# A change to a kernel

A Trainium2 kernel in raw Bass. Each change is traced through the code before it is run; then its result is given, and at the end why.

## The inputs

From the reference program:

~~~python
kernel_name = 'mk_adaln_ffn_d2_seqx_r4_9d0da3'
~~~

The reference program's inputs, by name, type and shape:

~~~text
x: float32 [64, 64, 1024]
cond_128: float32 [64, 128]
fside_S_0: float32 [64]
L0_cond_W0: float32 [128, 128]
L0_cond_b0: float32 [128]
L0_cond_W1: float32 [128, 128]
L0_cond_b1: float32 [128]
L0_cond_W2: float32 [128, 8]
L0_cond_b2: float32 [8]
L0_cond_weight: float32 [8, 64, 64, 1]
L0_cond_bias_k: float32 [8, 64]
L0_ffn_weight: float32 [1024, 1024]
L0_ffn_lora_A: float32 [8, 1024, 16]
L0_ffn_lora_B: float32 [8, 16, 1024]
L0_ffn_gw1: float32 [32, 1024]
L0_ffn_gb1: float32 [32]
L0_ffn_ln_gamma: float32 [32]
L0_ffn_ln_beta: float32 [32]
L0_ffn_gw2: float32 [8, 32]
L0_ffn_gb2: float32 [8]
L1_cond_weight: float32 [64, 16, 9]
L1_cond_c_weight: float32 [64, 128]
L1_ffn_W: float32 [1024, 1024]
L1_ffn_b: float32 [1024]
L1_ffn_Wq: float32 [256, 1024]
L1_ffn_Wk: float32 [256, 1024]
L1_ffn_A: float32 [8, 16, 1024]
L1_ffn_Bm: float32 [8, 1024, 16]
~~~

## The kernel

This version passes the check below. Parts that the changes do not touch are left out, as marked.

~~~python
from contextlib import ExitStack
import numpy as np
import concourse.bass as bass
from concourse import mybir
P = 128
B, C, D = 64, 64, 1024
J = D // P
TILES = B * C // P
E, R = 8, 16
ER = E * R
HG = 32
GRP, GC = 4, 16
TAPS, PAD = 9, 4
KATT, HID, EMB = 8, 128, 128
CAPACITY = int(3.0 * B * C / E)
ALPHA0 = 1.0 / R
LN_EPS = 1e-05
DK = 32
SCALE1 = float(1.0 / np.sqrt(DK))
OUT0 = HG + ER + D
BANK0 = 396
QK = E * DK
BANKS1 = [(0, 320), (320, 640), (640, 1152), (1152, 1664)]
OUT1 = 1664
ROW = ER + D
TMP0, Y0 = HG, HG + ER
END = HG + ROW
AHEAD, XB = 3, 4
SPLIT = BANK0 - HG
COLS0 = [BANK0, BANK0, OUT0 - 2 * BANK0]
S = J
W = P + 1
WS = 3 * P // 2
BG = 2 * GRP
ALU = mybir.AluOpType
ACT = mybir.ActivationFunctionType
# ... lines 37 to 39 left out
X = mybir.AxisListType.X
def program(nc, a, out):
    with ExitStack() as ctx:
        def sb(name, shape, dt=F32):
            return ctx.enter_context(nc.sbuf_tensor(name, shape, dt))
        def psum(name, shape):
            return ctx.enter_context(nc.psum_tensor(name, shape, F32))
        def sem(name):
            return ctx.enter_context(nc.semaphore(name))
        def pair(name):
            return [sem(f"{name}0"), sem(f"{name}1")]
        spill = nc.dram_tensor("spill", (B * C, ROW), F32, kind="Internal").ap()
        cond_rows = nc.dram_tensor("cond_rows", (B, C), F32, kind="Internal").ap()
        x1_round = nc.dram_tensor("x1_round", (2, 2, P, D // 2), F32, kind="Internal").ap()
        def f32(ap):
            return ap.bitcast(F32)
        def positions(u, h):
            return x1_round[u, h].rearrange("(b c) (s i) -> (c s) b i", c=GC, i=P)
        weights = sb("weights", [P, J * OUT1 * 2], F32R)
        w0 = weights[:, 0:3 * J * 2 * BANK0].rearrange("p (k j s n) -> p k j s n", k=3, j=J, s=2)
        w1 = weights[:, :].rearrange("p (j s n) -> p j s n", j=J, s=2)
        lhs_h = sb("lhs_h", [P, 2, J, P], F32R)
        lhs_l = sb("lhs_l", [P, 2, J, P], F32R)
# ... lines 63 to 72 left out
        xo = sb("xo", [P, 2, D])
# ... lines 74 to 81 left out
        lb0_h, lb0_l, lb1_h, lb1_l = (lora_b[:, k * D:(k + 1) * D] for k in range(4))
# ... lines 83 to 125 left out
        hw_h, hw_l = hw_hl[:, 0:P], hw_hl[:, P:2 * P]
# ... lines 127 to 130 left out
        def set_halves(part_of, h, w):
            n = part_of * 6 + h * 3 + w
            return [sets[n][:, 0:P], sets[n][:, P:2 * P]] if n < len(sets) else last_set
# ... lines 134 to 141 left out
        def by_batch(t):
            return isinstance(t, int) and t < 2
        def run_of(t, part_of, b, g):
            g0, flat = [r for r in runs01[t][part_of, b] if r[0] <= g][-1]
            return flat[:, (g - g0) * WS:(g - g0 + 1) * WS]
        def stationary(t, part_of, h, g, w):
            if by_batch(t):
                return run_of(t, part_of, h, g)[:, 64 * w:64 * w + P]
            return set_halves(part_of, h, w)[g]
        def z_blocks(w):
            return z[:, :, :].rearrange("p (b g) w -> p b g w", b=2)[:, :, :, w:w + P - 1:2]
        def tokens_of(t, tokens, h):
            if by_batch(t):
                return tokens[:, :, 64 * h:64 * h + 64]
            return tokens[:, :, :].rearrange("p j (b t) -> p j b t", b=2)[:, :, :, 32 * h:32 * h + 32]
        ps = psum("ps", [P, 8, 512])
        BY0, BM0, BC = (4, 5, 7), (1, 2, 3), (0, 6)
        BM_END = (4, 6)
        BP0, BP1, BQ = (0, 1), (2, 3), (4, 5, 6, 7)
# ... lines 161 to 167 left out
        CPACK = 754
# ... lines 169 to 189 left out
        def banks(name):
            return [sem(f"{name}_{k}") for k in range(3)]
# ... lines 192 to 195 left out
        counted, counts_pe = sem("counted"), sem("counts_pe")
        passed_dve, passed_sp, passed_pool = sem("passed_dve"), sem("passed_sp"), sem("passed_pool")
        passed_act = sem("passed_act")
        tables = sem("tables")
        link_s = sem("dve_link")
        row_in, tmp_in = pair("row_in"), sem("tmp_in")
        gexp, tmpw_ready = sem("gexp"), sem("tmpw_ready")
        tw_t, tw_hi, tw_lo = sem("tw_t"), sem("tw_hi"), sem("tw_lo")
        lora0, x1_ready, xb_ready = sem("lora0"), sem("x1_ready"), sem("xb_ready")
        x1_out, z_in = pair("x1_out"), sem("z_in")
        blank = sem("blank")
        z_hi, z_lo = sem("z_hi"), sem("z_lo")
        conv_done, conv_part, conv_read = sem("conv_done"), sem("conv_part"), sem("conv_read")
        cv_hi, cv_lo = sem("cv_hi"), sem("cv_lo")
        q_done, q_copied, k_done, hw_ready = sem("q_done"), sem("q_copied"), sem("k_done"), sem("hw_ready")
        sm_max, sm_exp = sem("sm_max"), sem("sm_exp")
        hw_t, hw_hi, hw_lo = sem("hw_t"), sem("hw_hi"), sem("hw_lo")
        y_done, y_read, stored = sem("y_done"), sem("y_read"), pair("stored")
        last_stored = pair("last_stored")
        def half_x(t, h):
            return xo[:, t, 512 * h:512 * h + 512].rearrange("p (j t) -> p j t", j=4)
        def later(t, n):
            return not isinstance(t, int) or t >= n
        def tiles(eng, body, head=2, tail=2):
            for t in range(head):
                body(t, t % 2, t // 2)
            with eng.Fori(head // 2, (TILES - tail) // 2) as it:
                for u in range(2):
                    body(it * 2 + u, u, it)
            for t in range(TILES - tail, TILES):
                body(t, t % 2, t // 2)
        def periods(eng, body):
            for t in range(8):
                body(t, t % XB, t // 2)
            with eng.Fori(2, 6) as it:
                for b in range(XB):
                    body(it * XB + b, b, it * 2 + b // 2)
            for t in range(24, TILES - AHEAD):
                body(t, t % XB, t // 2)
        def item(t, k):
            return (k - 1) * AHEAD + t - (TILES - AHEAD)
        def is_end(t, k):
            return isinstance(t, int) and t >= TILES - AHEAD and k > 0
        CATCH_UP = 24
        def routed(t):
            return t + 2 if isinstance(t, int) and t > CATCH_UP else t + 1
        def y_slot(t, k):
            if isinstance(t, int) and k == 0 and t in (1, 2):
                return t
            return (1, 2)[item(t, k) % 2] if is_end(t, k) else k
        def slot_before(t, k):
            if isinstance(t, int) and t < 3 and k == 0:
                return None
            if at(t, 0):
                return 0, k
            if is_end(t, k):
                i = item(t, k)
                return (i + 1, TILES - AHEAD - 1) if i < 2 else (1 + (i - 2) // AHEAD, TILES - AHEAD + (i - 2) % AHEAD)
            return k, t - 1
        def mix_bank(t, k):
            return BM_END[item(t, k) % 2] if is_end(t, k) else BM0[k]
        def row_part(t, u, k):
            lo, hi = BANK0 * k, min(BANK0 * k + BANK0, OUT0)
            return row_last[:, lo - BANK0:hi - BANK0] if at(t, TILES - 1) and k > 0 else row[:, u, lo:hi]
        def tw_bank(t):
            if isinstance(t, int) and t < 2:
                return BP1[t]
            return BQ[2] if at(t, 2) else BQ[1]
        def x1_row(t, u):
            return y01[t] if isinstance(t, int) and t < 2 else row[:, u, Y0:END]
        def at(t, n):
            return isinstance(t, int) and t == n
        def before_end(t, n):
            return not isinstance(t, int) or t + n < TILES
# ... lines 270 to 277 left out
        NCH = len(chunks)
# ... lines 279 to 282 left out
        THIRD = N1 + 1
# ... lines 284 to 286 left out
        before = [{8: [0, 1, 2, 3], 9: [4, 5, 6, 7], 11: [8], N0: [9, 11], N0 + 1: [11]}.get(n) or
                  [m for m in range(n) if where[m] == where[n]][-1:] for n in range(NCH)]
        aside = {4: N_LB0, 5: N_CONV, 6: N_LB1, 7: N1}
        def low_of(n):
            mine = [len(parts_of(m)) for m in range(n + 1) if (m in by_pool) == (n in by_pool)]
            return (stage_lo_pool if n in by_pool else stage_lo), sum(mine)
        def highs(n):
            return sum(len(parts_of(m)) for m in range(n + 1))
        def parts_of(n):
            src, hi, lo = chunks[n]
            if n != THIRD:
                return [(src, staged(n), hi, lo)]
            ends = [0, D, D + C * KATT, OUT1]
            free = [xo[:, 0, :], consts[:, 0:C * KATT], attc[:, :, :].rearrange("p t k -> p (t k)")]
            return [(src[:, a0:a1], to[:, 0:a1 - a0], hi[:, a0:a1], lo[:, a0:a1])
                    for a0, a1, to in zip(ends, ends[1:], free)]
        def staged(n):
            shape = chunks[n][1].shape[1:]
            size = int(np.prod(shape))
            flat = buffers[where[n]][:, 0:size]
            if len(shape) == 1:
                return flat
            return flat.rearrange("p (k n) -> p k n", k=shape[0]) if len(shape) == 2 else \
                flat.rearrange("p (m g n) -> p m g n", m=shape[0], g=shape[1])
        block = ctx.enter_context(nc.Block())
        @block.sync
        def _(sp):
            def chunk(n):
                for m in before[n]:
                    sp.wait_ge(*low_of(m))
                for src, to, _, _ in parts_of(n):
                    sp.dma_start(to, src).then_inc(stage_in[where[n]], 16)
            def load_xt(t, u):
                sp.dma_start(xo[:, u, :], a["xt"][bass.ts(t, P), :]).then_inc(xt_in[u], 16)
            def load_xr0(t, u):
                sp.dma_start(row[:, u, 0:BANK0], a["xr"][bass.ts(t, P), 0:BANK0]).then_inc(xr0_in[u], 16)
            def load_xr12(t, u):
                dst = row_last[:, :] if at(t, TILES - 1) else row[:, u, BANK0:OUT0]
                landed = last_in if at(t, TILES - 1) else xr12_in[u]
                sp.dma_start(dst, a["xr"][bass.ts(t, P), BANK0:OUT0]).then_inc(landed, 16)
            def spill0(t, u):
                sp.dma_start(spill[bass.ts(t, P), 0:SPLIT], row[:, u, HG:BANK0]).then_inc(spilled0[u], 16)
            def spill12(t, u):
                src = row_last[:, :] if at(t, TILES - 1) else row[:, u, BANK0:OUT0]
                sp.dma_start(spill[bass.ts(t, P), SPLIT:ROW], src).then_inc(spilled12[u], 16)
            def load_bias(t, u):
                src = cond_rows.rearrange("b o -> (b o)")[bass.ts(t, P)]
                sp.dma_start(bias_in[:, u, :], src.unsqueeze(0).to_broadcast([P, P])).then_inc(bias_ld[u], 16)
            sp.dma_start(xo[:, 0, 0:512], a["xt"][0:P, 0:512]).then_inc(first_in, 16)
            for n in range(4):
                chunk(n)
            sp.dma_start(xo[:, 0, 512:D], a["xt"][0:P, 512:D]).then_inc(xt_in[0], 16)
            for n in range(4, 8):
                chunk(n)
            sp.dma_start(cbuf[:, 0:CPACK], a["cpack"]).then_inc(cond_in, 16)
            sp.dma_start(xo[:, 1, 0:512], a["xt"][P:2 * P, 0:512]).then_inc(second_in, 16)
            sp.dma_start(xo[:, 1, 512:D], a["xt"][P:2 * P, 512:D]).then_inc(xt_in[1], 16)
            sp.wait_ge(x_lo, 1)
            load_xt(2, 0)
# ... lines 346 to 371 left out
            def counts(*values):
                return [v if isinstance(v, int) else sp.snap(v) for v in values]
            def x1_store(t, u):
                ready = counts(t * 2 + 1, t * 2 + 2)
                src = x1_row(t, u)
                if later(t, 2):
                    loaded_before, = counts(t * 32 - 32)
                    sp.wait_ge(z_in, loaded_before)
                    sp.sem_inc(passed_sp, 1)
                for h in range(2):
                    sp.wait_ge(x1_ready, ready[h])
                    q = slice(512 * h, 512 * h + 512)
                    sp.dma_start(x1_round[u, h], src[:, q]).then_inc(x1_out[h], 16)
            def z_load(t, u):
                out_done, split_before = counts(t * 16 + 16, t * 24)
                if at(t, 0):
                    sp.wait_ge(blank, 1)
                if later(t, 1):
                    sp.wait_ge(z_hi, split_before)
                    sp.wait_ge(z_lo, split_before)
                    sp.sem_inc(passed_sp, 1)
                for h in range(2):
                    sp.wait_ge(x1_out[h], out_done)
                    sp.sem_inc(passed_sp, 1)
                    w = 1 - h
                    sp.dma_start(z[64 * h:64 * h + 64, :, w:w + P], positions(u, h)).then_inc(z_in, 16)
# ... lines 398 to 423 left out
            def load_row(t, u):
                sp.dma_start(row[:, u, HG:END], spill[bass.ts(t, P), :]).then_inc(row_in[u], 16)
            periods(sp, phase_a)
            first_end = TILES - AHEAD
# ... lines 428 to 465 left out
            def next_row(t, u):
                added, left = counts(t * 2 - 2, t * 16 - 16)
                sp.wait_ge(xb_ready, added)
                for h in range(2):
                    sp.wait_ge(x1_out[h], left)
                    sp.sem_inc(passed_sp, 1)
                load_row(t, u)
            def next_bias(t, u):
                read_before, = counts(t * 8 - 8)
                sp.wait_ge(conv_read, read_before)
                sp.sem_inc(passed_sp, 1)
                load_bias(t, u)
            def phase_b(t, u, it):
                if before_end(t, 2):
                    next_bias(t + 2, u)
                    x1_store(t + 2, u)
                if before_end(t, 3):
                    next_row(t + 3, 1 - u)
                if before_end(t, 2):
                    z_load(t + 2, u)
                if at(t, TILES - 1):
                    for h in range(2):
                        sp.wait_ge(y_read, t * 2 + h + 1)
                        q = slice(512 * h, 512 * h + 512)
                        sp.dma_start(out[bass.ts(t, P), q], xo[:, u, q]).then_inc(last_stored[h], 16)
                    return
                twice, = counts(t * 2 + 2)
                sp.wait_ge(y_read, twice)
                sp.sem_inc(passed_sp, 1)
                sp.dma_start(out[bass.ts(t, P), :], xo[:, u, :]).then_inc(stored[u], 16)
            tiles(sp, phase_b, tail=4)
            for u in range(2):
                sp.wait_ge(stored[u], (TILES // 2 - u) * 16)
                sp.wait_ge(last_stored[u], 16)
        @block.gpsimd
        def _(pool):
            pool.memset(f32(ones[:, :]), 1.0).then_inc(zeroed, 1)
            pool.memset(eps[:, :], LN_EPS).then_inc(zeroed, 1)
            pool.memset(f32(mix_hl[:, :, :, :]), 0.0).then_inc(zeroed, 1)
            pool.memset(count[:, :], 0.0).then_inc(zeroed, 1)
            def mix_product(t):
                if later(t, 1):
                    pool.wait_ge(mix_ready, t * 2)
                    pool.sem_inc(passed_pool, 1)
                coef = attc[:, bass.ds(t, 1), :].to_broadcast([P, C, KATT])
                pool.tensor_tensor(mixw[:, :, :], attw[:, :, :], coef, ALU.mult).then_inc(mix_terms, 1)
            def row_init0(t, u, it):
                pool.wait_ge(biased0, t + 1)
                pool.wait_ge(xr0_in[u], it * 16 + 16)
                dst = row[:, u, 0:BANK0]
                pool.tensor_tensor(dst, dst, biased[:, 0:BANK0], ALU.add).then_inc(row_ready0, 1)
            def row_init12(t, u, it):
                pool.wait_ge(biased12, t + 1)
                if at(t, TILES - 1):
                    pool.wait_ge(last_in, 16)
                else:
                    pool.wait_ge(xr12_in[u], it * 16 + 16)
                dst = row_last[:, :] if at(t, TILES - 1) else row[:, u, BANK0:OUT0]
                pool.tensor_tensor(dst, dst, biased[:, BANK0:OUT0], ALU.add).then_inc(row_ready12, 1)
            def split_lo(n):
                pool.wait_ge(stage_hi, highs(n))
                _, hi, lo = chunks[n]
                pool.tensor_tensor(lo, staged(n), f32(hi), ALU.subtract).then_inc(stage_lo_pool, 1)
            pool.wait_ge(consts_in, 16)
            pool.wait_ge(attc_ready, 1)
# ... lines 531 to 534 left out
            def phase_a(t, b, it):
                u = b % 2
                if before_end(t, 4):
                    mix_product(t + 4)
                row_init12(t + 1, 1 - u, it + u)
                if before_end(t, 3):
                    row_init0(t + 3, 1 - u, it + 1 + u)
                if isinstance(t, int) and t in aside:
                    split_lo(aside[t])
                if at(t, 2):
                    pool.memset(z[:, :, :], 0.0).then_inc(blank, 1)
# ... lines 546 to 551 left out
            def phase_b(t, u, it):
                if at(t, 0):
                    pool.wait_ge(*low_of(THIRD))
                if at(t, 1):
                    split_lo(N1 + 4)
                    pool.wait_ge(z_lo, 48)
                    pool.wait_ge(spilled12[1], TILES // 2 * 16)
                pool.wait_ge(x1_ready, t * 2 + 2)
                if later(t, 2):
                    pool.wait_ge(stored[u], it * 16)
                src = x1_row(t, u)
                natural = xo[:, u, :].rearrange("p (i j) -> p j i", j=J)
                for h in range(2):
                    q = slice(512 * h, 512 * h + 512)
                    pool.tensor_tensor(natural[:, PAD * (1 - h):PAD * (1 - h) + J // 2, :],
                                       src[:, q].rearrange("p (s i) -> p s i", i=P),
                                       b1bc[:, q].rearrange("p (s i) -> p s i", i=P), ALU.add).then_inc(xb_ready, 1)
            tiles(pool, phase_b, tail=4)
        @block.scalar
        def _(act):
            def split_hi(n):
# ... lines 573 to 583 left out
                for _, whole_part, hi, _ in parts_of(n):
                    act.activation(hi, whole_part, ACT.Copy).then_inc(stage_hi, 1)
            def x_high(t, b, it):
                act.wait_ge(xt_in[b % 2], it * 16 + 16)
                if later(t, XB):
                    act.wait_ge(main_done[2], t - AHEAD)
                act.activation(x_hl[b][0], xo[:, b % 2, :].rearrange("p (j t) -> p j t", j=J),
                               ACT.Copy).then_inc(x_hi, 1)
            def y_high(t, k):
                act.wait_ge(main_done[k], t + 1)
                previous = slot_before(t, k)
                if previous is not None:
                    act.wait_ge(mix_done[previous[0]], previous[1] + 1)
                slot = y_slot(t, k)
                act.activation(yh[:, slot, 0:COLS0[k]], ps[:, BY0[slot], 0:COLS0[k]], ACT.Copy).then_inc(y_hi[k], 1)
            def bias0_of(t):
                if later(t, 1):
                    act.wait_ge(row_ready0, t)
                    act.sem_inc(passed_act, 1)
                act.activation(biased[:, 0:BANK0], wsum[:, 0:BANK0], ACT.Copy,
                               scale=aggc[:, bass.ds(t, 1)]).then_inc(biased0, 1)
            def bias12_of(t):
                if later(t, 1):
                    act.wait_ge(row_ready12, t)
                    act.sem_inc(passed_act, 1)
                act.activation(biased[:, BANK0:OUT0], wsum[:, BANK0:OUT0], ACT.Copy,
                               scale=aggc[:, bass.ds(t, 1)]).then_inc(biased12, 1)
            def column_sums(k):
                act.wait_ge(wsum_done, k + 1)
                act.activation(wsum[:, BANK0 * k:BANK0 * k + COLS0[k]], ps[:, BM0[k], 0:COLS0[k]],
                               ACT.Copy).then_inc(wsum_ready, 1)
            def root(t):
                act.wait_ge(var_ready, t + 1)
                act.activation(sc[:, 0:1], mv[:, 1:2], ACT.Sqrt, bias=eps[:, 0:1]).then_inc(std_ready, 1)
# ... lines 618 to 646 left out
            for h in range(2):
                q = slice(64 * h, 64 * h + 64)
                pick = ps[q, BC[1], 192:192 + B].rearrange("p (t two) -> p two t", two=2)[:, h, :]
                act.activation(aggc[q, :], pick, ACT.Copy).then_inc(aggc_ready, 1)
            act.wait_ge(wsum_ready, 1)
            act.wait_ge(aggc_ready, 2)
# ... lines 653 to 685 left out
            def tw_high(t):
                act.wait_ge(tw_t, t + 1)
                if later(t, 1):
                    act.wait_ge(lora0, t * 2)
                act.activation(tw_h, ps[:, tw_bank(t), 0:P], ACT.Copy).then_inc(tw_hi, 1)
            def z_high(t):
                if at(t, 0):
                    act.wait_ge(main_done[1], TILES)
                if at(t, 1):
                    act.wait_ge(mix_done[2], TILES)
                act.wait_ge(z_in, t * 32 + 32)
                if later(t, 2):
                    act.wait_ge(conv_done, t * 2)
                for h in range(2):
                    if by_batch(t):
                        for g, flat in runs01[t][0, h]:
                            run = flat.rearrange("p (g w i) -> p w g i", w=3, i=64)
                            n = run.shape[2]
                            for w in range(3):
                                act.activation(run[:, w], z_blocks(w)[:, h, g:g + n], ACT.Copy).then_inc(z_hi, n)
                        continue
                    for w in range(3):
                        act.activation(sets[h * 3 + w].rearrange("p (g b i) -> p b g i", g=2, b=2),
                                       z_blocks(w)[:, :, 2 * h:2 * h + 2], ACT.Copy).then_inc(z_hi, 4)
            def conv_high(t, u):
                for h in range(2):
                    act.wait_ge(conv_read, t * 8 + h * 4 + 4)
                    if h == 0 and later(t, 2):
                        act.wait_ge(y_done, t * 2 - 2)
                    act.activation(tokens_of(t, lhs_h[:, u], h), tokens_of(t, whole, h), ACT.Copy).then_inc(cv_hi, 1)
            def q_copy(t):
                act.wait_ge(q_done, t + 1)
                if later(t, 1):
                    act.wait_ge(hw_ready, t * 2)
                act.activation(qs, ps[:, BQ[0], 0:320], ACT.Copy).then_inc(q_copied, 1)
            def soft_exp(t):
                act.wait_ge(sm_max, t + 1)
                act.activation(e8[:, :], s8[:, :], ACT.Exp, bias=sc[:, 5:6], scale=SCALE1).then_inc(sm_exp, 1)
            def hw_high(t):
                act.wait_ge(hw_t, t + 1)
                if later(t, 1):
                    act.wait_ge(y_done, t * 2)
                act.activation(hw_h, ps[:, BQ[0], 384:512], ACT.Copy).then_inc(hw_hi, 1)
            y_high(TILES - 1, 0)
            bias12_of(TILES - 2)
# ... lines 731 to 747 left out
            conv_high(0, 0)
            y_high(TILES - 1, 2)
            split_hi(N1 + 5)
            z_high(1)
            def phase_b(t, u, it):
                if at(t, 0):
                    split_hi(N1 + 6)
                if before_end(t, 2):
                    tw_high(t + 2)
                if at(t, 0):
                    split_hi(N1 + 7)
                q_copy(t)
                soft_exp(t)
                if before_end(t, 1):
                    conv_high(t + 1, 1 - u)
                hw_high(t)
                if before_end(t, 2):
                    z_high(t + 2)
            tiles(act, phase_b, tail=4)
        @block.vector
        def _(dve):
            links = {"base": 0, "n": 0}
            def restart(base):
                links["base"], links["n"] = base, 0
            def link(ins, alone=False):
                links["n"] += 1
                ins.then_inc(link_s, 1)
                dve.wait_ge(link_s, links["base"] + links["n"])
                if alone:
                    dve.sem_inc(passed_dve, 1)
            def split_lo(n, first=0, count=3):
                dve.wait_ge(stage_hi, highs(n))
                for _, whole_part, hi, lo in parts_of(n)[first:first + count]:
                    dve.tensor_tensor(lo, whole_part, f32(hi), ALU.subtract).then_inc(stage_lo, 1)
            def mix_matrix(t, b):
                if later(t, XB):
                    dve.wait_ge(mix_terms, t - AHEAD)
# ... lines 785 to 796 left out
            def x_low(t, b):
                dve.wait_ge(x_hi, t + 1)
                hi, lo = x_hl[b]
                dve.tensor_tensor(lo, xo[:, b % 2, :].rearrange("p (j t) -> p j t", j=J), f32(hi),
                                  ALU.subtract).then_inc(x_lo, 1)
            def y_low(t, k):
                dve.wait_ge(y_hi[k], t + 1)
                slot, n = y_slot(t, k), COLS0[k]
                dve.tensor_tensor(yl[:, slot, 0:n], ps[:, BY0[slot], 0:n], f32(yh[:, slot, 0:n]),
                                  ALU.subtract).then_inc(y_lo[k], 1)
            def evict(t, u, k):
                dve.wait_ge(mix_done[k], t + 1)
                dve.wait_ge(row_ready0 if k == 0 else row_ready12, t + 1)
                dst = row_part(t, u, k)
                dve.tensor_tensor(dst, ps[:, mix_bank(t, k), 0:dst.shape[1]], dst, ALU.add).then_inc(mix_read[k], 1)
            def route(t, u):
                hg = row[:, u, 0:HG]
# ... lines 814 to 830 left out
                link(dve.tensor_tensor(dv, top[:, 1:2], top[:, 0:1], ALU.subtract))
                dve.tensor_tensor(count[:, :], count[:, :], oh, ALU.add).then_inc(counted, 1)
                dve.wait_ge(counted, t + 1)
            MIX_LINKS, ROUTE_LINKS = 3, 11
            A_LINKS = MIX_LINKS + ROUTE_LINKS
# ... lines 836 to 854 left out
            dve.wait_ge(cond_pe, 3)
            dve.tensor_tensor(lg, ps[0:B, BC[0], 64:64 + KATT], cb2, ALU.add).then_inc(cond_dve, 1)
            dve.wait_ge(cond_dve, 1)
            dve.tensor_reduce(am[:, 0:1], lg, X, ALU.max, negate=True).then_inc(cond_dve, 1)
# ... lines 859 to 867 left out
            dve.tensor_copy(attT, ps[0:KATT, BC[1], 64:64 + B]).then_inc(cond_dve, 1)
            dve.tensor_tensor(ctxo, ps[0:B, BC[1], 128:128 + C], fs_bc, ALU.add).then_inc(cond_dve, 1)
            dve.wait_ge(cond_pe, 6)
            dve.tensor_copy(attc[:, :, :].rearrange("p t k -> p (t k)"),
# ... lines 872 to 892 left out
            A_BASE = 2 + AHEAD * (MIX_LINKS + 1) + 1 + ROUTE_LINKS
            assert links["n"] == A_BASE - 2, links["n"]
            def links_before(t):
                caught_up = isinstance(t, int) and t > CATCH_UP
                return A_BASE + t * A_LINKS + (1 if later(t, 1) else 0) + (ROUTE_LINKS if caught_up else 0)
# ... lines 898 to 941 left out
            def x1_add(t, u):
                base = x1_row(t, u)
                if isinstance(t, int) and t < 2:
                    dve.wait_ge(row_in[t], 16)
                for h in range(2):
                    dve.wait_ge(lora0, t * 2 + h + 1)
                    q = slice(512 * h, 512 * h + 512)
                    dve.tensor_tensor(base[:, q], ps[:, BP0[h], :], base[:, q], ALU.add).then_inc(x1_ready, 1)
            def gates(t, u, it):
                first = isinstance(t, int) and t < 2
                src = tmp01[:, t, :] if first else row[:, u, TMP0:TMP0 + ER]
                wexp = oh_all[:, bass.ds(t, 1), 0:E].rearrange("p a e -> p (a e)")
                if first:
                    dve.wait_ge(tmp_in, 32)
                else:
                    dve.wait_ge(row_in[u], it * 16 + 16)
                if later(t, 1):
                    dve.wait_ge(tw_t, t)
                dve.tensor_tensor(tmpw[:, :, :], src.rearrange("p (e r) -> p e r", e=E),
                                  wexp[:, :, None].to_broadcast([P, E, R]), ALU.mult).then_inc(tmpw_ready, 1)
            def tw_low(t):
                dve.wait_ge(tw_hi, t + 1)
                dve.tensor_tensor(tw_l, ps[:, tw_bank(t), 0:P], f32(tw_h), ALU.subtract).then_inc(tw_lo, 1)
            def z_low(t):
                for h in range(2):
                    if by_batch(t):
                        dve.wait_ge(z_hi, t * 24 + h * 12 + 12)
                        for g, flat in runs01[t][1, h]:
                            if at(t, 0) and g == 3:
                                dve.wait_ge(lora0, 4)
                            run = flat.rearrange("p (g w i) -> p w g i", w=3, i=64)
                            n = run.shape[2]
                            high = [f for g0, f in runs01[t][0, h] if g0 <= g][-1]
                            skip = (g - max(g0 for g0, _ in runs01[t][0, h] if g0 <= g)) * WS
                            high = high[:, skip:skip + n * WS].rearrange("p (g w i) -> p w g i", w=3, i=64)
                            for w in range(3):
                                dve.tensor_tensor(run[:, w], z_blocks(w)[:, h, g:g + n], f32(high[:, w]),
                                                  ALU.subtract).then_inc(z_lo, n)
                        continue
                    for w in range(3):
                        dve.wait_ge(z_hi, t * 24 + h * 12 + w * 4 + 4)
                        n = 6 + h * 3 + w
                        high = sets[h * 3 + w].rearrange("p (g b i) -> p b g i", g=2, b=2)
                        if n < len(sets):
                            dve.tensor_tensor(sets[n].rearrange("p (g b i) -> p b g i", g=2, b=2),
                                              z_blocks(w)[:, :, 2 * h:2 * h + 2], f32(high),
                                              ALU.subtract).then_inc(z_lo, 4)
                            continue
                        for g in range(2):
                            dve.tensor_tensor(last_set[g].rearrange("p (b i) -> p b i", b=2),
                                              z_blocks(w)[:, :, 2 * h + g], f32(high[:, :, g]),
                                              ALU.subtract).then_inc(z_lo, 2)
            def conv_read_low(t, u, it):
                if at(t, 0):
                    for k in range(2):
                        dve.wait_ge(x1_out[k], 16)
                    dve.wait_ge(xb_ready, 2)
                for h in range(2):
                    dve.wait_ge(conv_done, t * 2 + h + 1)
# ... lines 1001 to 1006 left out
                    if by_batch(t):
# ... lines 1008 to 1011 left out
                        dve.tensor_tensor(dst, part0, add[:, :, None, :].to_broadcast([P, GRP, J, GC]),
                                          ALU.add).then_inc(conv_part, 4)
                        dve.wait_ge(conv_part, t * 8 + h * 4 + 4)
                        dve.tensor_tensor(dst, part1, dst, ALU.add).then_inc(conv_read, 4)
                        if at(t, 0) and h == 0:
                            evict(T2, 0, 2)
# ... lines 1018 to 1021 left out
                    for b in range(2):
                        for k in range(2):
                            q, to = slice(64 * b, 64 * b + 64), slice(64 * k, 64 * k + 64)
                            dve.tensor_tensor(where_to[to, b], parts[q, :, k, 0],
                                              add[to, b, :, None, :].to_broadcast([64, 2, J, GC]),
                                              ALU.add).then_inc(conv_part, 1)
                    dve.wait_ge(conv_part, t * 8 + h * 4 + 4)
                    for b in range(2):
                        for k in range(2):
                            q, to = slice(64 * b, 64 * b + 64), slice(64 * k, 64 * k + 64)
                            dve.tensor_tensor(where_to[to, b], parts[q, :, k, 1], where_to[to, b],
                                              ALU.add).then_inc(conv_read, 1)
                for h in range(2):
                    dve.wait_ge(cv_hi, t * 2 + h + 1)
                    dve.tensor_tensor(tokens_of(t, lhs_l[:, u], h), tokens_of(t, whole, h),
                                      f32(tokens_of(t, lhs_h[:, u], h)), ALU.subtract).then_inc(cv_lo, 1)
            y_low(T3, 0)
            evict(T1 - 1, 0, 2)
# ... lines 1040 to 1053 left out
            B_BASE = links_before(TILES - AHEAD) + links["n"]
# ... lines 1055 to 1078 left out
            S_LINKS = 6
# ... lines 1080 to 1086 left out
                link(dve.tensor_reduce(sc[:, 6:7], s8[:, :], X, ALU.max))
                dve.tensor_scalar(sc[:, 5:6], sc[:, 6:7], -SCALE1, None, ALU.mult).then_inc(sm_max, 1)
                dve.wait_ge(sm_exp, t + 1)
                link(dve.tensor_reduce(sc[:, 6:7], e8[:, :], X, ALU.add))
                link(dve.reciprocal(sc[:, 6:7], sc[:, 6:7]))
                link(dve.tensor_scalar(w8[:, :], e8[:, :], sc[:, 6:7], None, ALU.mult))
                if later(t, 1):
                    dve.wait_ge(hw_t, t)
                half = E // 2
                for h, src in ((0, qs[:, QK:QK + 64]), (1, ps[:, BQ[1], QK:QK + 64])):
                    ins = dve.tensor_tensor(hw[:, half * h:half * h + half, :],
                                            src.rearrange("p (e r) -> p e r", e=half),
                                            w8[:, half * h:half * h + half, None].to_broadcast([P, half, R]), ALU.mult)
                    ins.then_inc(hw_ready, 1)
            def hw_low(t):
                dve.wait_ge(hw_hi, t + 1)
                dve.tensor_tensor(hw_l, ps[:, BQ[0], 384:512], f32(hw_h), ALU.subtract).then_inc(hw_lo, 1)
            def y_out(t, u):
                for h in range(2):
                    dve.wait_ge(y_done, t * 2 + h + 1)
                    if h == 0:
                        dve.wait_ge(xb_ready, t * 2 + 2)
                    o = xo[:, u, 512 * h:512 * h + 512]
                    dve.tensor_tensor(o, ps[:, BQ[2 + h], :], o, ALU.add).then_inc(y_read, 1)
            def phase_b(t, u, it):
                if at(t, 0):
                    z_low(1)
                if at(t, 0):
                    split_lo(N1 + 6)
                if before_end(t, 2):
                    tw_low(t + 2)
                if at(t, 0):
                    split_lo(N1 + 7)
                if before_end(t, 2):
                    x1_add(t + 2, u)
                experts(t)
                if before_end(t, 1):
                    conv_read_low(t + 1, 1 - u, it + u)
                hw_low(t)
                if before_end(t, 3):
                    gates(t + 3, 1 - u, it + u + 1)
                if before_end(t, 2):
                    z_low(t + 2)
                y_out(t, u)
            tiles(dve, phase_b, tail=4)
        @block.tensor
        def _(pe):
            def split_product(out_ap, lhs, rhs, first=True, last=True):
                pe.matmul(out_ap, lhs[0], rhs[0], start=first, stop=False, skip_group_check=True)
                pe.matmul(out_ap, lhs[0], rhs[1], start=False, stop=False, skip_group_check=True)
                return pe.matmul(out_ap, lhs[1], rhs[0], start=False, stop=last, skip_group_check=True)
            def keep_warm(n):
                for _ in range(n):
                    pe.matmul(ps[:, BC[1], :], ones[:, :], wide, start=True, stop=True,
                              skip_group_check=True)
            def cond(step):
                if step == 0:
                    pe.wait_ge(cond_in, 16)
                    pe.matmul(ps[:, BC[0], 0:B], cw0, emb_t, start=True, stop=True).then_inc(cond_pe, 1)
                elif step == 1:
                    pe.wait_ge(cond_act, 1)
                    pe.matmul(ps[:, BC[1], 0:B], cw1, h1, start=True, stop=True).then_inc(cond_pe, 1)
                elif step == 2:
# ... lines 1150 to 1161 left out
            def column_sums(k):
                n = COLS0[k]
                for j in range(J):
                    if j % 4 == 0:
                        pe.wait_ge(*low_of(6 + k * 2 + j // 4))
                    for s in range(2):
                        mm = pe.matmul(ps[:, BM0[k], 0:n], ones[:, :], w0[:, k, j, s, 0:n],
                                       start=(j == 0 and s == 0), stop=(j == J - 1 and s == 1), skip_group_check=True)
                mm.then_inc(wsum_done, 1)
            def first_bank():
                (hi, lo), product, sums = x_hl[0], ps[:, BY0[0], 0:BANK0], ps[:, BM0[0], 0:BANK0]
                for j in range(J):
                    w_hi, w_lo, first, last = w0[:, 0, j, 0, :], w0[:, 0, j, 1, :], j == 0, j == J - 1
                    if j % 4 == 0:
                        pe.wait_ge(*((first_hi, 1) if first else (x_hi, 1)))
                    pe.wait_ge(stage_hi, j + 1)
                    pe.matmul(product, hi[:, j, :], w_hi, start=first, stop=False, skip_group_check=True)
                    pe.matmul(sums, ones[:, :], w_hi, start=first, stop=False, skip_group_check=True)
                    if j % 4 == 0:
                        pe.wait_ge(*((first_lo, 1) if first else (x_lo, 1)))
                    pe.matmul(product, lo[:, j, :], w_hi, start=False, stop=False, skip_group_check=True)
                    pe.wait_ge(*low_of(j))
# ... lines 1184 to 1239 left out
            def phase_a(t, b, it):
                main(t, b, 1)
                if at(t, 0):
                    mix(1, 1, 0)
                    column_sums(2)
                mix(t + 2, (b + 2) % XB, 0)
                main(t, b, 2)
                mix(t, b, 1)
                main(t + AHEAD, (b + AHEAD) % XB, 0)
                mix(t, b, 2)
            periods(pe, phase_a)
            def tw_turn(t):
                pe.wait_ge(tmpw_ready, t + 1)
                pe.transpose(ps[:, tw_bank(t), 0:P], tmpw[:, :, :].rearrange("p e r -> p (e r)"), eye[:, :]).then_inc(tw_t, 1)
            def lora_first(t):
                pe.wait_ge(tw_hi, t + 1)
                pe.wait_ge(tw_lo, t + 1)
                if later(t, 1):
                    if at(t, 1):
                        pe.wait_ge(x1_ready, 2)
                    else:
                        pe.wait_ge(conv_read, t * 8 - 8)
                for h in range(2):
                    q = slice(512 * h, 512 * h + 512)
                    split_product(ps[:, BP0[h], :], (tw_h, tw_l), (lb0_h[:, q], lb0_l[:, q])).then_inc(lora0, 1)
            def conv(t, h):
                pe.wait_ge(z_lo, t * 24 + h * 12 + 12)
# ... lines 1267 to 1278 left out
                    return
                for g in range(2):
                    dst = ps[:, (BP1, BP0)[h][g], :].rearrange("p (k s n) -> p k s n", k=2, s=2)
                    both = conv_hl[:, :, 2 * h + g, :, :]
                    for w, out_k, rows in ((1, slice(0, 2), slice(0, 2)), (0, slice(0, 1), slice(1, 2)),
                                           (2, slice(1, 2), slice(0, 1))):
                        pe.matmul(dst[:, out_k], stationary(t, 0, h, g, w), both[:, rows], start=(w == 1), stop=False,
                                  skip_group_check=True)
                        mm = pe.matmul(dst[:, out_k, 0, :], stationary(t, 1, h, g, w), both[:, rows, 0, :], start=False,
                                       stop=(w == 2), skip_group_check=True)
                mm.then_inc(conv_done, 1)
            def second(t, u, k, j0, j1, done=None):
                lo, hi = BANKS1[k]
                for n in range(j0, j1):
                    j = n
                    if at(t, 0):
                        j = order1[n]
                        pe.wait_ge(*low_of(N1 + n))
                    mm = split_product(ps[:, BQ[k], 0:hi - lo], (lhs_h[:, u, j, :], lhs_l[:, u, j, :]),
                                       (w1[:, j, 0, lo:hi], w1[:, j, 1, lo:hi]), n == 0, n == J - 1 and k < 2)
                if done is not None:
                    mm.then_inc(done, 1)
            T1, T2, T3 = TILES - 3, TILES - 2, TILES - 1
            B1, B2, B3 = T1 % XB, T2 % XB, T3 % XB
            main(T1, B1, 1, 0, 4)
            mix(T3, B3, 0)
            main(T1, B1, 1, 4, 8)
            main(T2, B2, 1, 0, 6)
            pe.wait_ge(counted, TILES)
            pe.matmul(ps[:, BC[0], 0:2 * E], f32(ones[:, :]), count[:, :], start=True, stop=True).then_inc(counts_pe, 1)
            main(T2, B2, 1, 6, 8)
            mix(T1, B1, 1)
            main(T3, B3, 1, 0, 4)
            tw_turn(0)
            mix(T2, B2, 1)
            main(T3, B3, 1, 4, 6)
            pe.wait_ge(*low_of(N_LB0))
            lora_first(0)
# ... lines 1317 to 1333 left out
            def phase_b(t, u, it):
                nxt = before_end(t, 1)
                pe.wait_ge(cv_hi, t * 2 + 2)
                pe.wait_ge(cv_lo, t * 2 + 2)
                if later(t, 1):
                    pe.wait_ge(hw_lo, t)
                    pe.wait_ge(hw_ready, t * 2)
                if at(t, 0):
                    pe.wait_ge(mix_read[2], TILES - 1)
                    for n in range(J):
                        if n == 6:
                            pe.wait_ge(tw_lo, 3)
                            second(0, 0, 2, 0, 4)
                        if n == 7:
                            lora_first(2)
                        second(0, 0, 0, n, n + 1, q_done if n == J - 1 else None)
                        second(0, 0, 1, n, n + 1, k_done if n == J - 1 else None)
                        if n == 1:
                            mix(T3, B3, 2)
                            second(0, 0, 3, 0, 1)
                        if 0 < n < 6:
                            second(0, 0, 3, n, n + 1)
                        if n == 4:
                            pe.wait_ge(mix_read[2], TILES)
                            tw_turn(2)
                else:
                    second(t, u, 0, 0, 4)
                    if before_end(t, 2):
                        tw_turn(t + 2)
                    second(t, u, 0, 4, 8, q_done)
                    if before_end(t, 2):
                        lora_first(t + 2)
                    second(t, u, 1, 0, 8, k_done)
                if nxt:
                    conv(t + 1, 0)
                if later(t, 1):
                    pe.wait_ge(y_read, t * 2)
                    second(t, u, 2, 0, 4)
                if nxt:
                    conv(t + 1, 1)
                late = 5 if at(t, TILES - 1) else 7
                second(t, u, 2, 4, late)
                pe.wait_ge(hw_ready, t * 2 + 2)
                pe.transpose(ps[:, BQ[0], 384:512], hw[:, :, :].rearrange("p e r -> p (e r)"),
                             eye[:, :]).then_inc(hw_t, 1)
                second(t, u, 2, late, 8)
                if not at(t, TILES - 1):
                    second(t, u, 3, 6 if at(t, 0) else 0, 8)
                pe.wait_ge(hw_hi, t + 1)
                pe.wait_ge(hw_lo, t + 1)
                for h in range(2):
                    if at(t, TILES - 1) and h == 1:
                        second(t, u, 3, 0, 8)
                    q = slice(512 * h, 512 * h + 512)
                    split_product(ps[:, BQ[2 + h], :], (hw_h, hw_l), (lb1_h[:, q], lb1_l[:, q]),
                                  first=False).then_inc(y_done, 1)
            tiles(pe, phase_b, tail=4)
def by_position(w):
    w = w.reshape(w.shape[:-1] + (P, J))
    w = np.concatenate([w[..., J - PAD:], w[..., :J - PAD]], axis=-1)
    return np.swapaxes(w, -1, -2).reshape(w.shape[:-2] + (D,))
def laid_out(v):
    f = {k: np.ascontiguousarray(np.asarray(w)) for k, w in v.items()}
    rows = f["x"].reshape(B * C, D)
    a = {"xt": rows.reshape(TILES, P, J, P).transpose(0, 3, 2, 1).reshape(TILES * P, D),
         "xr": np.concatenate([np.tile(f["L0_ffn_gb1"], (B * C, 1)), np.zeros((B * C, ER), rows.dtype),
                               by_position(rows)], axis=1)}
    bias_k = np.zeros((P, 2 * C), np.float32)
    bias_k[0:KATT] = np.tile(f["L0_cond_bias_k"], (1, 2))
    b = np.arange(B)[:, None]
    by_batch = np.zeros((P, KATT + C + P + TILES), np.float32)
# ... lines 1405 to 1412 left out
    a["consts"] = np.concatenate([np.concatenate([attw, attw]), np.eye(P, dtype=np.float32),
                                  np.tile(np.arange(E, dtype=np.float32), (P, 1))], axis=1)
# ... lines 1415 to 1435 left out
def kernel(**inputs):
    import concourse.bacc as bacc
    from concourse.bass_utils import run_bass_kernel_spmd
    arrays = laid_out(inputs)
    nc = bacc.Bacc("TRN2", target_bir_lowering=False, num_devices=1, dynamic_dma_scratch_size=4096)
    a = {n: nc.dram_tensor(f"in_{n}", w.shape, mybir.dt.from_np(w.dtype), kind="ExternalInput").ap()
         for n, w in arrays.items()}
    out = nc.dram_tensor("out_x", (B * C, D), F32, kind="ExternalOutput").ap()
    program(nc, a, out)
    r = run_bass_kernel_spmd(nc, [{f"in_{n}": w for n, w in arrays.items()}], core_ids=[0])
    return r.results[0]["out_x"].reshape(B, C, D)
~~~

## The check

Each version is built for the chip and then run in the instruction-level simulator with its race detector on. The run must end, and the outputs must be finite and agree with the reference within bounds. A version can fail by a data race, a semaphore race, a deadlock, NaN or inf, wrong values, a read of memory that it has not written, or a refusal by the build. The simulator fills memory that was never written with NaN and refuses most reads of bytes that still belong to an earlier tile.

## Change 1, to the kernel above

~~~diff
--- before.py
+++ after.py
@@ -211,7 +211,7 @@
         sm_max, sm_exp = sem("sm_max"), sem("sm_exp")
         hw_t, hw_hi, hw_lo = sem("hw_t"), sem("hw_hi"), sem("hw_lo")
         y_done, y_read, stored = sem("y_done"), sem("y_read"), pair("stored")
-        last_stored = pair("last_stored")
+        last_stored, seeded, last_quarter = pair("last_stored"), sem("seeded"), pair("last_quarter")
         def half_x(t, h):
             return xo[:, t, 512 * h:512 * h + 512].rearrange("p (j t) -> p j t", j=4)
         def later(t, n):
@@ -484,10 +484,10 @@
                 if before_end(t, 2):
                     z_load(t + 2, u)
                 if at(t, TILES - 1):
-                    for h in range(2):
-                        sp.wait_ge(y_read, t * 2 + h + 1)
-                        q = slice(512 * h, 512 * h + 512)
-                        sp.dma_start(out[bass.ts(t, P), q], xo[:, u, q]).then_inc(last_stored[h], 16)
+                    sp.wait_ge(y_read, t * 2 + 1)
+                    sp.dma_start(out[bass.ts(t, P), 0:512], xo[:, u, 0:512]).then_inc(last_stored[0], 16)
+                    sp.wait_ge(last_quarter[1], 1)
+                    sp.dma_start(out[bass.ts(t, P), 768:D], xo[:, u, 768:D]).then_inc(last_stored[1], 16)
                     return
                 twice, = counts(t * 2 + 2)
                 sp.wait_ge(y_read, twice)
@@ -496,7 +496,7 @@
             tiles(sp, phase_b, tail=4)
             for u in range(2):
                 sp.wait_ge(stored[u], (TILES // 2 - u) * 16)
-                sp.wait_ge(last_stored[u], 16)
+                sp.wait_ge(last_stored[u], 16 + 16 * u)
         @block.gpsimd
         def _(pool):
             pool.memset(f32(ones[:, :]), 1.0).then_inc(zeroed, 1)
@@ -763,6 +763,11 @@
                 hw_high(t)
                 if before_end(t, 2):
                     z_high(t + 2)
+                if at(t, TILES - 1):
+                    act.wait_ge(y_done, t * 2 + 2)
+                    act.activation(xo[:, u, 512:768], ps[:, BQ[3], 0:256], ACT.Copy).then_inc(last_quarter[0], 1)
+                    act.wait_ge(last_quarter[0], 1)
+                    act.dma_start(out[bass.ts(t, P), 512:768], xo[:, u, 512:768]).then_inc(last_stored[1], 16)
             tiles(act, phase_b, tail=4)
         @block.vector
         def _(dve):
@@ -1102,13 +1107,17 @@
                 dve.wait_ge(hw_hi, t + 1)
                 dve.tensor_tensor(hw_l, ps[:, BQ[0], 384:512], f32(hw_h), ALU.subtract).then_inc(hw_lo, 1)
             def y_out(t, u):
-                for h in range(2):
+                for h in range(1 if at(t, TILES - 1) else 2):
                     dve.wait_ge(y_done, t * 2 + h + 1)
                     if h == 0:
                         dve.wait_ge(xb_ready, t * 2 + 2)
                     o = xo[:, u, 512 * h:512 * h + 512]
                     dve.tensor_tensor(o, ps[:, BQ[2 + h], :], o, ALU.add).then_inc(y_read, 1)
             def phase_b(t, u, it):
+                if at(t, TILES - 1):
+                    dve.wait_ge(y_read, t * 2)
+                    dve.wait_ge(xb_ready, t * 2 + 2)
+                    dve.tensor_copy(ps[:, BQ[3], :], xo[:, u, 512:D]).then_inc(seeded, 1)
                 if at(t, 0):
                     z_low(1)
                 if at(t, 0):
@@ -1128,6 +1137,9 @@
                 if before_end(t, 2):
                     z_low(t + 2)
                 y_out(t, u)
+                if at(t, TILES - 1):
+                    dve.wait_ge(y_done, t * 2 + 2)
+                    dve.tensor_copy(xo[:, u, 768:D], ps[:, BQ[3], 256:512]).then_inc(last_quarter[1], 1)
             tiles(dve, phase_b, tail=4)
         @block.tensor
         def _(pe):
@@ -1294,8 +1306,12 @@
                     if at(t, 0):
                         j = order1[n]
                         pe.wait_ge(*low_of(N1 + n))
+                    on_top = at(t, TILES - 1) and k == 3
+                    if on_top and n == 0:
+                        pe.wait_ge(seeded, 1)
                     mm = split_product(ps[:, BQ[k], 0:hi - lo], (lhs_h[:, u, j, :], lhs_l[:, u, j, :]),
-                                       (w1[:, j, 0, lo:hi], w1[:, j, 1, lo:hi]), n == 0, n == J - 1 and k < 2)
+                                       (w1[:, j, 0, lo:hi], w1[:, j, 1, lo:hi]), n == 0 and not on_top,
+                                       n == J - 1 and k < 2)
                 if done is not None:
                     mm.then_inc(done, 1)
             T1, T2, T3 = TILES - 3, TILES - 2, TILES - 1
~~~

### Trace

1. Hunks in order.
 - Semaphores: `seeded` and the pair `last_quarter` are added.
 - SP, last tile: columns 0:512 are stored on `y_read`, and 768:D on `last_quarter[1]`. The `y_read` wait for h=1 goes.
 - SP end: `last_stored[u]` is waited to 16 + 16u.
 - ACT, last tile: after `y_done`, PSUM `BQ[3]` columns 0:256 are copied to `xo[:, u, 512:768]`, then stored by a DMA on ACT.
 - DVE `y_out`: only h=0 at t=31.
 - DVE, start of phase_b(31): `xo[:, u, 512:D]` is copied into `ps[:, BQ[3], :]`, incrementing `seeded`.
 - DVE, end of phase_b(31): `BQ[3]` columns 256:512 are copied to `xo[:, u, 768:D]`.
 - PE `second`: for t=31, k=3 there is a wait on `seeded`, and no start flag.

2. Constants. TILES = 64*64/128 = 32, so the last tile is t=31 with u=1 and it=15. `tiles(..., tail=4)` runs t=28..31 with Python integers, so `at(t, TILES - 1)` is decided while tracing and only that trip changes. BQ = (4,5,6,7), so `BQ[3]` is bank 7. `BANKS1[3]` = (1152, 1664) is 512 columns, the whole bank.

3. Can the seed overwrite live data in bank 7? Before it, DVE's y_out(30) waits `y_done` 61 and 62 and reads banks 6 and 7, bringing `y_read` to 62. The seed waits `y_read` >= t*2 = 62, so that read has completed, and the PE's tile 30 writes finished before `y_done` 62. The PE's next write to bank 7 is `second(31, u, 3, 0, 8)`, which waits `seeded` 1. In the printed code nothing else uses bank 7 in between: the convolution uses `BP0`/`BP1` (banks 0..3), and the transpose of `hw` writes bank 4. Closed by the pair `y_read` and `seeded`.

4. Is the seed source complete? Pool writes `xo[:, 1, :]` through `natural` in two parts, j 4..8 for h=0 and j 0..4 for h=1. The view is `(i j) -> j i`, so both parts fall into every column range. Both are needed, and they bring `xb_ready` to 64. The seed waits `xb_ready` >= 31*2+2 = 64. Closed.

5. Does that earlier wait make a cycle? Pool's phase_b(31) waits `x1_ready` 64 and `stored[1]` 15*16 = 240. The former comes from `x1_add(31)` in DVE's phase_b(29). The latter comes from stores of tiles 1,3,...,29, fifteen stores, the last after `y_read` 60. SP's `z_load(31)` ahead of that store waits `z_hi` and `z_lo` 744, which ACT and DVE reach with tile 30's split in their phase_b(28). None of these depends on DVE having begun tile 31. No cycle.

6. Is a PSUM seed written by DVE kept by a matmul with no start? The Trainium skill, page "PSUM — Partial Sum Buffer", says DVE writes do not touch the written-bits, and that a matmul without `first_mm` adds where the bit is set and overwrites where it is clear. For tile 30, `second(30, u, 3, 0, 8)` starts at n=0 with 512 columns and 128 output partitions, so it clears and then sets the bits on all four quadrants and all columns. The matmuls after it, including the `lb1` product, keep them set; a stop flag clears nothing. No start reaches bank 7 after that. At t=31 the expression `n == 0 and not on_top` is False at n=0. Every matmul therefore adds: seed + second + `lb1` product. The nonzero seed is safe here because the bits are known set. The dtype is fp32, legal for a DVE write into PSUM.

7. Is the seed added exactly once? The removed h=1 trip of `y_out` did the addition of `o`. The two plain copies out of bank 7 replace it, 0:256 to 512:768 and 256:512 to 768:1024. Widths and offsets agree. The values are right if the reads are intact.

8. PE order at t=31: `split_product` for h=0 gives `y_done` 63, then `second(..., 3, 0, 8)`, then h=1 gives 64. The seed precedes DVE's `experts(31)`, so the PE's `seeded` wait cannot depend on itself: the seed needs only items from tiles 30 and earlier stages.

9. Stores. `y_read` ends at 63; SP waits 63, and the PE's largest wait on it is 62. SP stores 768:D after `last_quarter[1]` 1, set by DVE's copy. ACT waits on its own `last_quarter[0]` before its DMA, so the data has landed. `last_stored[1]` receives 16 from each of two DMAs and is read only at 32, the full sum, so a partial mix of increments cannot satisfy it. `last_stored[0]` is read at 16. Output columns 0:512, 512:768 and 768:1024 are disjoint and complete.

10. `xo` overwrites. ACT writes 512:768, which the seed read earlier. The chain is seed, `seeded`, PE, `y_done` 64, ACT. DVE's write of 768:D has the same chain. Closed.

11. How are the two readers of bank 7 ordered? ACT runs `act.wait_ge(y_done, t * 2 + 2)`, then reads `ps[:, BQ[3], 0:256]`. DVE runs `dve.wait_ge(y_done, t * 2 + 2)`, then reads `ps[:, BQ[3], 256:512]`. Both are released by the same increment, 64. ACT has finished `hw_high(31)` long before, since `y_done` 64 needs `hw_hi` 32. DVE has finished `hw_low(31)` for the same reason; what it has left is `y_out` h=0 on bank 6, released at 63, which the PE's eight `split_product` calls of 512 columns can easily cover. Both engines are then likely parked on `y_done` 64.

12. Does any other line order them? `last_quarter[0]` is waited only by ACT, `last_quarter[1]` only by SP. Neither engine waits for the other. The columns are disjoint, but both reads cover 128 partitions of one bank, hence all four quadrants. The same PSUM page states that ScalarE and VectorE accesses to one bank and quadrant at once raise `PSUM_COLLISION`, read against read and disjoint columns included, and that colliding readers mostly get wrong data. The earlier form had DVE alone reading bank 7. The suspicion stands as an unordered bank conflict.

13. Other added operands: ACT may read PSUM and write SBUF, and may issue a DMA between SBUF and DRAM. The `link_s` counts are untouched, because the new DVE instructions do not use `link`. The hidden `experts` body still runs after the seed and need not change.

14. Weighing. The seed, the accumulate bits, the counts and the stores close. One access pair remains: ACT's and DVE's reads of bank 7 after `y_done` 64, with nothing between them and near-simultaneous release. The forecast is a PSUM bank conflict at the last tile. The doubt is whether the check counts two reads of disjoint columns as a conflict; if it does not, nothing else found would stop the version.

Verdict before the run: it fails with a data race (chance of passing: 36 in 100).

### Result

The version failed with a data race.

~~~text
PsumBankConflict: PSUM bank conflict (core 0): Activation READ(ps) and the earlier DVE READ(ps) both use PSUM bank 7, partitions 0-31, and nothing orders them: the earlier instruction is DVE instruction #2140 and engine Activation is only synchronized with DVE instructions through #2138.
Prior Instruction I-4109 : DVE TensorCopy wait:S[y_done]>=64 out=[dt.float32@xo_set+1792:[[2048, 128], [1, 256]]] in=[dt.float32@ps_set+3840:[[4096, 128], [1, 256]]]  update:S[last_quarter1]++1
Current Instruction I-1980 : ACT Activation wait:S[y_done]>=64 out=[dt.float32@xo_set+1536:[[2048, 128], [1, 256]]] in=[dt.float32@ps_set+3584:[[4096, 128], [1, 256]], 0, 1, 0] func=ActivationFunctionType.Copy  update:S[last_quarter0]++1
~~~

## Trying a fix

Steps 11 and 12 found it: DVE #2140, the TensorCopy of `ps[:, BQ[3], 256:512]`, and ACT's I-1980 on columns 0:256 share bank 7, both released by `y_done` 64. ACT knows DVE only through #2138. ACT must wait for `last_quarter[1]`, already incremented by that copy.

~~~diff
--- before.py
+++ after.py
@@ -766,4 +766,5 @@
                 if at(t, TILES - 1):
                     act.wait_ge(y_done, t * 2 + 2)
+                    act.wait_ge(last_quarter[1], 1)
                     act.activation(xo[:, u, 512:768], ps[:, BQ[3], 0:256], ACT.Copy).then_inc(last_quarter[0], 1)
                     act.wait_ge(last_quarter[0], 1)
~~~

`last_quarter[1]` is raised when DVE's copy completes, so ACT reads bank 7 only afterwards. DVE waits on nothing ACT does after `hw_high(31)`, so no cycle forms. The semaphore is raised once, and SP and ACT both wait for 1. The seed, the split stores and the total of 32 stay. The remaining risk is a fault the conflict hid, such as the seeded accumulation or the second store; the trace's arithmetic speaks against it. Chance of passing: 90 in 100.

The patched version passed the check.

The pass confirms that `act.wait_ge(last_quarter[1], 1)` puts ACT's read of bank 7 after DVE's, though the patched version was not run on a chip. It cures the fault with one wait, which makes the `y_done` wait above it redundant. It gives up the overlap of the two quarter copies but keeps the seed and the split stores. The seed was not tested alone.

## Why change 1 failed

Two engines must not access one PSUM bank and quadrant at once, two reads of disjoint columns included: that is the rule of the message and of the Trainium skill's page "PSUM — Partial Sum Buffer". Before the change a single DVE instruction, the second trip of `y_out(31)`, read bank 7 here, so there was no second read to order.

A chip would be harmed when the reads overlap, which one shared release makes likely.

The trace in hindsight. The forecast was right, by the right cause. Steps 11 and 12 decided it.

Step 8 is imprecise in "the seed needs only items from tiles 30 and earlier stages": the seed waits `xb_ready` 64, which includes Pool's two additions of tile 31. Its conclusion still holds, since those hang on `x1_ready` 64, from DVE's phase_b(29), and on `stored[1]` 240.

The first result settles step 14's doubt: two reads of disjoint columns count as a conflict. The patched version keeps the seed, so its pass bears out, in the simulator, step 6's nonzero seed and the sums of step 7. Steps 3 and 13 leaned partly on left-out code (`experts`, `conv`).

To carry over. When two engines access one PSUM bank on a common quadrant, as ScalarE and VectorE do here in a split evacuation, look for waits that order the two accesses against each other. A shared wait on the matmul does not, and disjoint columns do not help.
